# A change to a kernel

A Trainium2 kernel in Tile for eight cores. Each change is traced through the code before it is run; then its result is given, and at the end why.

## The inputs

From the reference program:

~~~python
kernel_name = 'mk_seq_preln_d1_jaxref_r8_3473b1'
~~~

The reference program's inputs, by name, type and shape, before any split over the cores:

~~~text
L0_attn_tokens: bfloat16 [16, 256, 128]
L0_attn_Wqg: bfloat16 [128, 1280]
L0_attn_Wkv: bfloat16 [128, 1280]
L0_attn_Wout: bfloat16 [1024, 128]
L0_ffn_gate_kernel: bfloat16 [128, 16]
L0_ffn_gate_bias: bfloat16 [16]
L0_ffn_w_gate: bfloat16 [16, 128, 64]
L0_ffn_w_up: bfloat16 [16, 128, 64]
L0_ffn_w_down: bfloat16 [16, 64, 128]
L0_ffn_sw_gate: bfloat16 [128, 128]
L0_ffn_sw_up: bfloat16 [128, 128]
L0_ffn_sw_down: bfloat16 [128, 128]
~~~

## The kernel

This version passes the check below.

~~~python
import numpy as np
import ml_dtypes
from concourse import mybir
F32 = mybir.dt.float32
BF = mybir.dt.bfloat16
I32 = mybir.dt.int32
AF = mybir.ActivationFunctionType
ALU = mybir.AluOpType
def input_shard_spec():
    return {"L0_attn_tokens": (("core_a", "core_b", "hbm"), None, None)}
def _consts():
    ident = np.eye(128)
    r = np.arange(128)
    blkq = np.zeros((128, 2, 16))
    blkv = np.zeros((128, 8, 16))
    for c in range(2):
        blkq[r, c, 8 * c + r // 16] = 1
    for c in range(8):
        blkv[r, c, 2 * c + r // 64] = 1
    sel = np.zeros((16, 8, 128))
    for c in range(8):
        sel[2 * c + r // 64, c, r] = 1
    a = np.concatenate([ident, blkq.reshape(128, -1), blkv.reshape(128, -1)], axis=1)
    return a.astype(ml_dtypes.bfloat16), sel.reshape(16, -1).astype(ml_dtypes.bfloat16), ident.astype(np.float32)
def kernel(tc, ins, outs):
    nc = tc.nc
    out = outs[0]
    x = ins["L0_attn_tokens"]
    ca, cs, cf = _consts()
    ca_d = nc.inline_tensor(ca, name="const_a")
    cs_d = nc.inline_tensor(cs, name="const_s")
    cf_d = nc.inline_tensor(cf, name="const_f")
    V, S, G, T, D = nc.vector, nc.scalar, nc.gpsimd, nc.tensor, nc.sync
    with (
        tc.sbuf_pool(name="const", bufs=1) as cp,
        tc.psum_pool(name="psS", bufs=2) as pS,
        tc.psum_pool(name="psA", bufs=2) as pA,
        tc.psum_pool(name="psm", bufs=2) as pm_,
    ):
        xs = [cp.tile([128, 2, 128], BF, name=f"xs{b}") for b in range(2)]
        xv = x.rearrange("b (p t) d -> p b t d", t=2)
        cst = cp.tile([128, 128 + 32 + 128], BF, name="cst")
        wkv = cp.tile([128, 16, 80], BF, name="wkv")
        wqg = cp.tile([128, 16, 80], BF, name="wqg")
        sel = cp.tile([16, 8, 128], BF, name="sel")
        idf = cp.tile([128, 128], F32, name="idf")
        wo = cp.tile([128, 8, 128], BF, name="wo")
        gk = cp.tile([128, 16], BF, name="gk")
        gb = cp.tile([128, 16], BF, name="gb")
        wg = cp.tile([128, 18, 64], BF, name="wg")
        wu = cp.tile([128, 18, 64], BF, name="wu")
        wd = cp.tile([128, 9, 128], BF, name="wd")
        D.dma_start(out=xs[0][:], in_=xv[:, 0])
        S.dma_start(out=wkv[:], in_=ins["L0_attn_Wkv"].rearrange("d (h e) -> d h e", h=16))
        D.dma_start(out=cst[:], in_=ca_d[:, :])
        S.dma_start(out=wqg[:], in_=ins["L0_attn_Wqg"].rearrange("d (h e) -> d h e", h=16))
        S.preload_act_table(AF.Silu)
        D.dma_start(out=xs[1][:], in_=xv[:, 1])
        D.dma_start(out=wo[:], in_=ins["L0_attn_Wout"].rearrange("(c p) d -> p c d", p=128))
        D.dma_start(out=sel[:], in_=cs_d[:, :].rearrange("h (c r) -> h c r", c=8))
        D.dma_start(out=idf[:], in_=cf_d[:, :])
        D.dma_start(out=gk[:], in_=ins["L0_ffn_gate_kernel"][:, :])
        D.dma_start(out=gb[:], in_=ins["L0_ffn_gate_bias"].rearrange("(o e) -> o e", o=1).to_broadcast((128, 16)))
        D.dma_start(out=wg[:, 0:16], in_=ins["L0_ffn_w_gate"].rearrange("e h m -> h e m"))
        D.dma_start(out=wu[:, 0:16], in_=ins["L0_ffn_w_up"].rearrange("e h m -> h e m"))
        D.dma_start(out=wg[:, 16:18], in_=ins["L0_ffn_sw_gate"].rearrange("h (e m) -> h e m", e=2))
        D.dma_start(out=wu[:, 16:18], in_=ins["L0_ffn_sw_up"].rearrange("h (e m) -> h e m", e=2))
        D.dma_start(out=wd[:, 0:8], in_=ins["L0_ffn_w_down"].rearrange("(c e) m d -> (e m) c d", e=2))
        D.dma_start(out=wd[:, 8], in_=ins["L0_ffn_sw_down"][:, :])
        idb = cst[:, 0:128]
        blkq = cst[:, 128:160].rearrange("p (c h) -> p c h", c=2)
        blkv = cst[:, 160:288].rearrange("p (c h) -> p c h", c=8)
        wkp = cp.tile([128, 2, 2, 4, 2, 16], BF, name="wkp")
        wvp = cp.tile([128, 16, 64], BF, name="wvp")
        wq = cp.tile([128, 16, 16], BF, name="wq")
        wgt = cp.tile([128, 16, 64], BF, name="wgt")
        gkf = cp.tile([128, 16], F32, name="gkf")
        gbf = cp.tile([128, 2, 16], F32, name="gbf")
        gs = [cp.tile([128, 2, 8], F32, name=f"gs{b}") for b in range(2)]
        mh = cp.tile([128, 2], F32, name="mh")
        G.memset(wkp[:], 0.0)
        G.memset(mh[:], -0.5)
        for b in range(2):
            G.memset(gs[b][:], -1e30)
        wkq = wkv[:].rearrange("q (c g p) e -> q c g p e", c=2, p=2)
        def prep0():
            for p in range(2):
                for c in range(2):
                    V.tensor_copy(out=wkp[:, c, p, :, p, :], in_=wkq[:, c, :, p, 0:16])
            G.tensor_copy(out=wvp[:], in_=wkv[:, :, 16:80])
            V.tensor_copy(out=wq[:], in_=wqg[:, :, 0:16])
            G.tensor_copy(out=wgt[:], in_=wqg[:, :, 16:80])
        def prep1():
            V.tensor_copy(out=gkf[:], in_=gk[:])
            for t in range(2):
                V.tensor_scalar(out=gbf[:, t], in0=gb[:], scalar1=0.5, scalar2=None, op0=ALU.add)
        def rsqrt(v, b, tag):
            y = cp.tile([128, 32], F32, name=f"{tag}y{b}")
            y3 = cp.tile([128, 32], F32, name=f"{tag}z{b}")
            a = cp.tile([128, 32], F32, name=f"{tag}a{b}")
            V.tensor_scalar(out=y[:].bitcast(I32), in0=v.bitcast(I32), scalar1=-0.5, scalar2=float(0x5F3759DF),
                            op0=ALU.mult, op1=ALU.add)
            V.tensor_tensor(out=a[:], in0=y[:], in1=v, op=ALU.mult)
            V.tensor_scalar(out=y3[:], in0=y[:], scalar1=0.375, scalar2=None, op0=ALU.mult)
            V.tensor_tensor(out=a[:], in0=a[:], in1=y[:], op=ALU.mult)
            V.scalar_tensor_tensor(out=a[:], in0=a[:], scalar=-10.0 / 3.0, in1=a[:], op0=ALU.add, op1=ALU.mult)
            V.scalar_tensor_tensor(out=y[:], in0=a[:], scalar=5.0, in1=y3[:], op0=ALU.add, op1=ALU.mult)
            return y
        def stats(src, tag):
            st = cp.tile([128, 2, 6], F32, name=tag + "st")
            mv = cp.tile([128, 2, 2], F32, name=tag + "mv")
            ve = cp.tile([128, 2], F32, name=tag + "ve")
            y = cp.tile([128, 2], F32, name=tag + "y")
            for t in range(2):
                V.bn_stats(out=st[:, t], in_=src[:, t])
            for t in range(2):
                V.bn_aggr(out=mv[:, t], in_=st[:, t])
            V.tensor_scalar(out=ve[:], in0=mv[:, :, 1], scalar1=1e-5, scalar2=None, op0=ALU.add)
            G.tensor_tensor(out=y[:], in0=ve[:], in1=mh[:], op=ALU.pow)
            return mv, y
        def normalize(src, mv, y, dst):
            for t in range(2):
                V.tensor_scalar(out=dst[:, t], in0=src[:, t], scalar1=mv[:, t, 0:1], scalar2=y[:, t : t + 1],
                                op0=ALU.subtract, op1=ALU.mult)
        fin = [cp.tile([128, 2, 128], BF, name=f"fin{b}") for b in range(2)]
        every = [cp.tile([128, 8, 256], BF, name=f"every{b}") for b in range(2)]
        def small(shape, dt, pad):
            return pm_.tile(shape, dt, name="m", padded_shape=pad)
        def big(n=4):
            return pS.tile([128, n, 256], F32, name="S", padded_shape=[128, 4, 256])
        def bcast_t(src, tag):
            tp = small([16, 256], BF, [128, 1024])
            for t in range(2):
                T.transpose(tp[:, t * 128 : (t + 1) * 128], src[:, t], idb)
            o = cp.tile([16, 256], BF, name=tag + "T")
            V.tensor_copy(out=o[:], in_=tp[:])
            return o
        def batch(b):
            def tl(shape, dt, name):
                return cp.tile(shape, dt, name=f"{name}_{b}")
            xb_ = xs[b]
            xn = tl([128, 2, 128], BF, "xn")
            mv, y = stats(xb_, f"l1{b}")
            normalize(xb_, mv, y, xn)
            yield "ln1"
            xnt = tl([128, 256], BF, "xnt")
            tp = small([128, 256], BF, [128, 1024])
            for t in range(2):
                T.transpose(tp[:, t * 128 : (t + 1) * 128], xn[:, t], idb)
            V.tensor_copy(out=xnt[:], in_=tp[:])
            yield "xnt"
            kp = big()
            for c in range(4):
                T.matmul(kp[:, c], lhsT=wkp[:, c // 2, c % 2].rearrange("q g p d -> q (g p d)"), rhs=xnt[:], start=True, stop=True)
            kt = tl([128, 2, 2, 256], BF, "kt")
            ktf = kt[:].rearrange("q c p t -> q (c p) t")
            S.copy(out=ktf, in_=kp[:])
            qp = small([128, 2, 256], F32, [128, 2, 256])
            for c in range(2):
                T.matmul(qp[:, c], lhsT=wq[:, 8 * c : 8 * c + 8].rearrange("q h d -> q (h d)"), rhs=xnt[:], start=True, stop=True)
            qt = tl([128, 2, 256], BF, "qt")
            V.tensor_copy(out=qt[:], in_=qp[:])
            q2 = tl([128, 2, 256], BF, "q2")
            k2 = tl([128, 4, 256], BF, "k2")
            G.tensor_tensor(out=q2[:], in0=qt[:], in1=qt[:], op=ALU.mult)
            V.tensor_tensor(out=k2[:], in0=ktf, in1=ktf, op=ALU.mult)
            v2 = tl([128, 8, 256], BF, "v2")
            for hf in range(2):
                vt = big()
                for c in range(4):
                    T.matmul(vt[:, c], lhsT=wvp[:, 8 * hf + 2 * c : 8 * hf + 2 * c + 2].rearrange("q p d -> q (p d)"), rhs=xnt[:], start=True, stop=True)
                S.activation(out=v2[:, 4 * hf : 4 * hf + 4], in_=vt[:], func=AF.Square)
            yield "kqv"
            nm = small([128, 2, 3, 16], F32, [128, 2, 16, 16])
            for t in range(2):
                sl = slice(t * 128, (t + 1) * 128)
                for c in range(2):
                    T.matmul(nm[:, t, 0], lhsT=q2[:, c, sl], rhs=blkq[:, c], start=c == 0, stop=c == 1)
                for c in range(4):
                    T.matmul(nm[:, t, 1], lhsT=k2[:, c, sl], rhs=blkq[:, c // 2], start=c == 0, stop=c == 3)
                for c in range(8):
                    T.matmul(nm[:, t, 2], lhsT=v2[:, c, sl], rhs=blkv[:, c], start=c == 0, stop=c == 7)
            nq = tl([128, 3, 2, 16], F32, "nq")
            V.tensor_scalar(out=nq[:], in0=nm[:].rearrange("p t k h -> p k t h"), scalar1=1e-24, scalar2=None, op0=ALU.max)
            w = rsqrt(nq[:, 2].rearrange("p t h -> p (t h)"), b, "vr")
            rk = tl([128, 2, 2, 16], F32, "rk")
            V.reciprocal(out=rk[:], in_=nq[:, 0:2])
            wv = tl([128, 2, 16], F32, "wv")
            V.tensor_tensor(out=wv[:], in0=w[:].rearrange("p (t h) -> p t h", t=2), in1=rk[:, 1], op=ALU.mult)
            rq = rk[:, 0]
            rq2 = tl([128, 2, 16], F32, "rq2")
            G.tensor_tensor(out=rq2[:], in0=rq, in1=rq, op=ALU.mult)
            yield "norms"
            vn = tl([128, 2, 16, 64], BF, "vn")
            for t in range(2):
                vp = big()
                vpf = vp[:].rearrange("p a d -> p (a d)")
                for hh in range(2):
                    T.matmul(vpf[:, hh * 512 : hh * 512 + 512], lhsT=xnt[:, t * 128 : (t + 1) * 128],
                             rhs=wvp[:, 8 * hh : 8 * hh + 8].rearrange("q p d -> q (p d)"), start=True, stop=True)
                V.tensor_tensor(out=vn[:, t], in0=vpf.rearrange("p (h d) -> p h d", d=64),
                                in1=wv[:, t, :, None].to_broadcast((128, 16, 64)), op=ALU.mult)
            yield "vn"
            tg = tl([128, 8, 256], BF, "tg")
            for hf in range(2):
                gp = big()
                for c in range(4):
                    cc = hf * 4 + c
                    T.matmul(gp[:, c], lhsT=wgt[:, 2 * cc : 2 * cc + 2].rearrange("q p d -> q (p d)"), rhs=xnt[:], start=True, stop=True)
                S.activation(out=tg[:, hf * 4 : hf * 4 + 4], in_=gp[:], func=AF.Silu)
                S.activation(out=tg[:, hf * 4 : hf * 4 + 4], in_=tg[:, hf * 4 : hf * 4 + 4], func=AF.Tanh)
                yield f"gate{hf}"
            m1 = tl([128, 8, 256], BF, "m1")
            a2 = tl([128, 8, 256], BF, "a2")
            for c in range(2):
                for hf in range(2):
                    rr = []
                    for p in range(2):
                        sps = pS.tile([128, 2, 2, 256], F32, name="S")
                        for jt in range(2):
                            for gi in range(2):
                                g = 2 * hf + gi
                                T.matmul(sps[:, gi, jt], lhsT=kt[32 * g : 32 * g + 32, c, p, jt * 128 : (jt + 1) * 128],
                                         rhs=qt[32 * g : 32 * g + 32, c], start=True, stop=True)
                        r = tl([128, 2, 2, 256], BF, f"r{c}{hf}{p}")
                        r2 = tl([128, 2, 2, 256], BF, f"r2{c}{hf}{p}")
                        S.activation(out=r[:], in_=sps[:], func=AF.Relu)
                        V.tensor_tensor(out=r2[:], in0=r[:], in1=r[:], op=ALU.mult)
                        rr.append(r2)
                    ag = pA.tile([128, 2, 256], F32, name="A")
                    for gi in range(2):
                        for jt in range(2):
                            for p in range(2):
                                h = 8 * c + 2 * (2 * hf + gi) + p
                                T.matmul(ag[64 * p : 64 * p + 64, gi], lhsT=vn[:, jt, h], rhs=rr[p][:, gi, jt],
                                         start=jt == 0, stop=jt == 1)
                    sl = slice(4 * c + 2 * hf, 4 * c + 2 * hf + 2)
                    S.activation(out=a2[:, sl], in_=ag[:], func=AF.Square)
                    V.tensor_tensor(out=m1[:, sl], in0=ag[:], in1=tg[:, sl], op=ALU.mult)
                    yield f"at{c}{hf}"
            n2 = small([128, 2, 16], F32, [128, 32, 16])
            for t in range(2):
                for c in range(8):
                    T.matmul(n2[:, t], lhsT=a2[:, c, t * 128 : (t + 1) * 128], rhs=blkv[:, c], start=c == 0, stop=c == 7)
            z = tl([128, 2, 16], F32, "z")
            V.tensor_tensor(out=z[:], in0=n2[:], in1=rq2[:], op=ALU.mult)
            zf = z[:].rearrange("p t h -> p (t h)")
            yy = rsqrt(zf, b, "zr")
            yv = yy[:].rearrange("p (t h) -> p t h", t=2)
            n = tl([128, 2, 16], F32, "n")
            V.tensor_tensor(out=n[:], in0=z[:], in1=yv, op=ALU.mult)
            S.activation(out=n[:], in_=n[:], func=AF.Tanh)
            yq = tl([128, 2, 16], F32, "yq")
            V.scalar_tensor_tensor(out=yq[:], in0=yv, scalar=1e12, in1=rq, op0=ALU.min, op1=ALU.mult)
            fb = tl([128, 2, 16], BF, "fb")
            V.tensor_tensor(out=fb[:], in0=yq[:], in1=n[:], op=ALU.mult)
            yield "f"
            fT = bcast_t(fb, f"f{b}")
            ao = tl([128, 8, 256], BF, "ao")
            for hf in range(2):
                bp = big()
                for c in range(4):
                    T.matmul(bp[:, c], lhsT=sel[:, hf * 4 + c], rhs=fT[:], start=True, stop=True)
                sl = slice(hf * 4, hf * 4 + 4)
                V.tensor_tensor(out=ao[:, sl], in0=bp[:], in1=m1[:, sl], op=ALU.mult)
            yield "ao"
            yp = small([128, 2, 128], F32, [128, 4, 128])
            for t in range(2):
                for c in range(8):
                    T.matmul(yp[:, t], lhsT=ao[:, c, t * 128 : (t + 1) * 128], rhs=wo[:, c], start=c == 0, stop=c == 7)
            x1 = tl([128, 2, 128], F32, "x1")
            V.tensor_tensor(out=x1[:], in0=yp[:], in1=xb_[:], op=ALU.add)
            yield "x1"
            x2 = tl([128, 2, 128], F32, "x2")
            mv, y = stats(x1, f"l2{b}")
            normalize(x1, mv, y, x2)
            tp = small([128, 256], F32, [128, 512])
            for t in range(2):
                T.transpose(tp[:, t * 128 : (t + 1) * 128], x2[:, t], idf[:])
            xf = tl([128, 256], F32, "x2f")
            V.tensor_copy(out=xf[:], in_=tp[:])
            xb = tl([128, 256], BF, "x2b")
            S.copy(out=xb[:], in_=tp[:])
            yield "ln2"
            lg = small([128, 2, 16], F32, [128, 32, 16])
            for t in range(2):
                T.matmul(lg[:, t], lhsT=xf[:, t * 128 : (t + 1) * 128], rhs=gkf[:], start=True, stop=True)
            th = tl([128, 2, 16], F32, "th")
            S.activation(out=th[:], in_=lg[:], func=AF.Tanh, scale=0.5)
            sc = tl([128, 2, 16], F32, "sc")
            V.scalar_tensor_tensor(out=sc[:], in0=th[:], scalar=0.5, in1=gbf[:], op0=ALU.mult, op1=ALU.add)
            e4 = sc[:].rearrange("p t (g a e) -> p (t g) a e", a=2, e=2)
            px = tl([128, 8, 2], F32, "px")
            pp = tl([128, 8, 2], F32, "pp")
            ga = tl([128, 8], F32, "ga")
            gc = tl([128, 8], F32, "gc")
            V.tensor_tensor(out=px[:], in0=e4[:, :, :, 0], in1=e4[:, :, :, 1], op=ALU.max)
            V.tensor_tensor(out=pp[:], in0=e4[:, :, :, 0], in1=e4[:, :, :, 1], op=ALU.add)
            V.tensor_tensor(out=ga[:], in0=px[:, :, 0], in1=px[:, :, 1], op=ALU.add)
            V.tensor_tensor(out=gc[:], in0=pp[:, :, 0], in1=pp[:, :, 1], op=ALU.max)
            V.tensor_tensor(out=gs[b][:, :, 0:4], in0=ga[:].rearrange("p (t g) -> p t g", t=2),
                            in1=gc[:].rearrange("p (t g) -> p t g", t=2), op=ALU.max)
            t8 = tl([128, 2, 8], F32, "t8")
            mk = tl([128, 2, 4, 4], F32, "mk")
            m8 = tl([128, 2, 8], F32, "m8")
            cm = tl([128, 2, 16], F32, "cm")
            dn = tl([128, 2], F32, "dn")
            cb = tl([128, 2, 16], BF, "cb")
            mkf = mk[:].rearrange("p t g e -> p t (g e)")
            for t in range(2):
                V.max(out=t8[:, t], in_=gs[b][:, t])
            for t in range(2):
                V.scalar_tensor_tensor(out=mk[:, t], in0=gs[b][:, t, 0:4, None].to_broadcast((128, 4, 4)), scalar=t8[:, t, 1:2],
                                       in1=sc[:, t].rearrange("p (g e) -> p g e", g=4), op0=ALU.is_ge, op1=ALU.mult)
            for t in range(2):
                V.max(out=m8[:, t], in_=mkf[:, t])
            for t in range(2):
                V.scalar_tensor_tensor(out=cm[:, t], in0=mkf[:, t], scalar=m8[:, t, 3:4], in1=mkf[:, t],
                                       op0=ALU.is_ge, op1=ALU.mult)
            V.tensor_reduce(out=dn[:], in_=m8[:, :, 0:4], op=ALU.add, axis=mybir.AxisListType.X)
            V.tensor_scalar(out=dn[:], in0=dn[:], scalar1=1e-20, scalar2=0.4, op0=ALU.add, op1=ALU.mult)
            V.reciprocal(out=dn[:], in_=dn[:])
            V.tensor_tensor(out=cb[:], in0=cm[:], in1=dn[:, :, None].to_broadcast((128, 2, 16)), op=ALU.mult)
            yield "router"
            it = tl([128, 9, 256], BF, "it")
            wgv = wg[:].rearrange("q (c e) m -> q c (e m)", e=2)
            wuv = wu[:].rearrange("q (c e) m -> q c (e m)", e=2)
            for c0 in (0, 2, 4, 6, 8):
                nn = min(2, 9 - c0)
                gu = big()
                for c in range(nn):
                    T.matmul(gu[:, c], lhsT=wgv[:, c0 + c], rhs=xb[:], start=True, stop=True)
                for c in range(nn):
                    T.matmul(gu[:, 2 + c], lhsT=wuv[:, c0 + c], rhs=xb[:], start=True, stop=True)
                sg = tl([128, 2, 256], BF, f"sg{c0}")
                S.activation(out=sg[:, 0:nn], in_=gu[:, 0:nn], func=AF.Silu)
                V.tensor_tensor(out=it[:, c0 : c0 + nn], in0=gu[:, 2 : 2 + nn], in1=sg[:, 0:nn], op=ALU.mult)
                yield f"gu{c0}"
            ct = bcast_t(cb, f"c{b}")
            for c0 in (0, 4):
                bp = big()
                for c in range(4):
                    T.matmul(bp[:, c], lhsT=sel[:, c0 + c], rhs=ct[:], start=True, stop=True)
                V.tensor_tensor(out=it[:, c0 : c0 + 4], in0=bp[:], in1=it[:, c0 : c0 + 4], op=ALU.mult)
            yield "c"
            yp = small([128, 2, 128], F32, [128, 4, 128])
            for t in range(2):
                for i, c in enumerate((8, 0, 1, 2, 3, 4, 5, 6, 7)):
                    T.matmul(yp[:, t], lhsT=it[:, c, t * 128 : (t + 1) * 128], rhs=wd[:, c], start=i == 0, stop=i == 8)
            V.tensor_tensor(out=fin[b][:], in0=yp[:], in1=x1[:], op=ALU.add)
            yield "end"
        gens = [batch(0), batch(1)]
        def run(b, upto):
            for name in gens[b]:
                if name == upto:
                    return
            raise AssertionError(upto)
        run(0, "ln1")
        prep0()
        run(0, "xnt")
        run(0, "kqv")
        run(0, "norms")
        run(1, "ln1")
        run(0, "gate0")
        run(0, "at00")
        run(1, "kqv")
        run(0, "at11")
        prep1()
        run(1, "norms")
        run(1, "gate1")
        run(0, "router")
        run(1, "at10")
        run(0, "gu8")
        run(1, "at11")
        run(0, "end")
        run(1, "end")
        groups = [list(range(8))]
        with tc.collective(replica_groups=groups, shared_outs=[e[:] for e in every], sems=2) as cc:
            for b in range(2):
                inc = cc.remote_dma_broadcast_einops(every[b][:], fin[b][:].rearrange("p t d -> p (t d)"), remote_sem=cc.sems[b],
                                               repeat="R p f -> S p R f")
                cc.wait_inc(cc.sems[b], inc, acquire=[every[b][:]])
        ov = out.rearrange("(r b) (p t) d -> b p r (t d)", b=2, t=2)
        for b in range(2):
            D.dma_start(out=ov[b], in_=every[b][:])
~~~

## The check

Each version is built for the chip and then run in the instruction-level simulator with its race detector on. The run must end, and the outputs must be finite and agree with the reference within bounds. A version can fail by a data race, a semaphore race, a deadlock, NaN or inf, wrong values, a read of memory that it has not written, or a refusal by the build. The simulator fills memory that was never written with NaN and refuses most reads of bytes that still belong to an earlier tile. Tile gives a tile its slot at its first write; tiles of one tag take their slots in the order in which the code first writes them, while other ready work may be reordered; a deadlock over slots is found when the kernel is built. The race detector takes semaphore waits and drains, with what follows from them, as order. Queue order serves between TensorE's matmuls and transposes, except in the row-tile case below; on another engine it does not order a compute instruction's write after an earlier compute instruction's read, whatever the distance. It also counts as data races, when nothing orders them, two engines on one PSUM bank and 32-partition quadrant, reads included; two matmuls from different row tiles of one tiling mode into one bank and quadrant; and two Pool instructions in which different Q7 cores both read or both write the same 16 partitions, the cores being counted from each operand's start partition. A wait on an engine's compute instruction covers its earlier compute instructions. Most reads of SBUF or PSUM bytes last written under another tensor's name are refused, padding included.

## Change 1, to the kernel above

~~~diff
--- before.py
+++ after.py
@@ -33,8 +33,8 @@
     V, S, G, T, D = nc.vector, nc.scalar, nc.gpsimd, nc.tensor, nc.sync
     with (
         tc.sbuf_pool(name="const", bufs=1) as cp,
-        tc.psum_pool(name="psS", bufs=2) as pS,
-        tc.psum_pool(name="psA", bufs=2) as pA,
+        tc.psum_pool(name="psS", bufs=3) as pS,
+        tc.psum_pool(name="psA", bufs=1) as pA,
         tc.psum_pool(name="psm", bufs=2) as pm_,
     ):
         xs = [cp.tile([128, 2, 128], BF, name=f"xs{b}") for b in range(2)]
@@ -67,6 +67,11 @@
         D.dma_start(out=wu[:, 16:18], in_=ins["L0_ffn_sw_up"].rearrange("h (e m) -> h e m", e=2))
         D.dma_start(out=wd[:, 0:8], in_=ins["L0_ffn_w_down"].rearrange("(c e) m d -> (e m) c d", e=2))
         D.dma_start(out=wd[:, 8], in_=ins["L0_ffn_sw_down"][:, :])
+        wz = cp.tile([128, 512], BF, name="wz")
+        V.memset(wz[:], 0.0)
+        warm = pA.tile([128, 512], F32, name="A")
+        for _ in range(14):
+            T.matmul(warm[:], lhsT=wz[:, 0:128], rhs=wz[:], start=True, stop=True)
         idb = cst[:, 0:128]
         blkq = cst[:, 128:160].rearrange("p (c h) -> p c h", c=2)
         blkv = cst[:, 160:288].rearrange("p (c h) -> p c h", c=8)
@@ -129,7 +134,7 @@
         def big(n=4):
             return pS.tile([128, n, 256], F32, name="S", padded_shape=[128, 4, 256])
         def bcast_t(src, tag):
-            tp = small([16, 256], BF, [128, 1024])
+            tp = small([16, 256], BF, [128, 512])
             for t in range(2):
                 T.transpose(tp[:, t * 128 : (t + 1) * 128], src[:, t], idb)
             o = cp.tile([16, 256], BF, name=tag + "T")
@@ -144,7 +149,7 @@
             normalize(xb_, mv, y, xn)
             yield "ln1"
             xnt = tl([128, 256], BF, "xnt")
-            tp = small([128, 256], BF, [128, 1024])
+            tp = small([128, 256], BF, [128, 512])
             for t in range(2):
                 T.transpose(tp[:, t * 128 : (t + 1) * 128], xn[:, t], idb)
             V.tensor_copy(out=xnt[:], in_=tp[:])
@@ -155,7 +160,7 @@
             kt = tl([128, 2, 2, 256], BF, "kt")
             ktf = kt[:].rearrange("q c p t -> q (c p) t")
             S.copy(out=ktf, in_=kp[:])
-            qp = small([128, 2, 256], F32, [128, 2, 256])
+            qp = big(2)
             for c in range(2):
                 T.matmul(qp[:, c], lhsT=wq[:, 8 * c : 8 * c + 8].rearrange("q h d -> q (h d)"), rhs=xnt[:], start=True, stop=True)
             qt = tl([128, 2, 256], BF, "qt")
@@ -171,7 +176,7 @@
                     T.matmul(vt[:, c], lhsT=wvp[:, 8 * hf + 2 * c : 8 * hf + 2 * c + 2].rearrange("q p d -> q (p d)"), rhs=xnt[:], start=True, stop=True)
                 S.activation(out=v2[:, 4 * hf : 4 * hf + 4], in_=vt[:], func=AF.Square)
             yield "kqv"
-            nm = small([128, 2, 3, 16], F32, [128, 2, 16, 16])
+            nm = small([128, 2, 3, 16], F32, [128, 2, 8, 16])
             for t in range(2):
                 sl = slice(t * 128, (t + 1) * 128)
                 for c in range(2):
@@ -186,7 +191,7 @@
             rk = tl([128, 2, 2, 16], F32, "rk")
             V.reciprocal(out=rk[:], in_=nq[:, 0:2])
             wv = tl([128, 2, 16], F32, "wv")
-            V.tensor_tensor(out=wv[:], in0=w[:].rearrange("p (t h) -> p t h", t=2), in1=rk[:, 1], op=ALU.mult)
+            hold = V.tensor_tensor(out=wv[:], in0=w[:].rearrange("p (t h) -> p t h", t=2), in1=rk[:, 1], op=ALU.mult)
             rq = rk[:, 0]
             rq2 = tl([128, 2, 16], F32, "rq2")
             G.tensor_tensor(out=rq2[:], in0=rq, in1=rq, op=ALU.mult)
@@ -196,23 +201,24 @@
                 vp = big()
                 vpf = vp[:].rearrange("p a d -> p (a d)")
                 for hh in range(2):
-                    T.matmul(vpf[:, hh * 512 : hh * 512 + 512], lhsT=xnt[:, t * 128 : (t + 1) * 128],
+                    i = T.matmul(vpf[:, hh * 512 : hh * 512 + 512], lhsT=xnt[:, t * 128 : (t + 1) * 128],
                              rhs=wvp[:, 8 * hh : 8 * hh + 8].rearrange("q p d -> q (p d)"), start=True, stop=True)
+                    if hh == 0:
+                        tc.add_manual_dep(i.ins, hold.ins.name, mybir.DependencyInfo(mybir.DependencyClass.NoSync, mybir.DependencyReason.DATA), reason="hold")
                 V.tensor_tensor(out=vn[:, t], in0=vpf.rearrange("p (h d) -> p h d", d=64),
                                 in1=wv[:, t, :, None].to_broadcast((128, 16, 64)), op=ALU.mult)
             yield "vn"
             tg = tl([128, 8, 256], BF, "tg")
-            for hf in range(2):
-                gp = big()
-                for c in range(4):
-                    cc = hf * 4 + c
-                    T.matmul(gp[:, c], lhsT=wgt[:, 2 * cc : 2 * cc + 2].rearrange("q p d -> q (p d)"), rhs=xnt[:], start=True, stop=True)
-                S.activation(out=tg[:, hf * 4 : hf * 4 + 4], in_=gp[:], func=AF.Silu)
-                S.activation(out=tg[:, hf * 4 : hf * 4 + 4], in_=tg[:, hf * 4 : hf * 4 + 4], func=AF.Tanh)
-                yield f"gate{hf}"
             m1 = tl([128, 8, 256], BF, "m1")
             a2 = tl([128, 8, 256], BF, "a2")
             for c in range(2):
+                gp = big()
+                for e in range(4):
+                    cc = c * 4 + e
+                    T.matmul(gp[:, e], lhsT=wgt[:, 2 * cc : 2 * cc + 2].rearrange("q p d -> q (p d)"), rhs=xnt[:], start=True, stop=True)
+                S.activation(out=tg[:, c * 4 : c * 4 + 4], in_=gp[:], func=AF.Silu)
+                S.activation(out=tg[:, c * 4 : c * 4 + 4], in_=tg[:, c * 4 : c * 4 + 4], func=AF.Tanh)
+                yield f"gate{c}"
                 for hf in range(2):
                     rr = []
                     for p in range(2):
@@ -235,10 +241,16 @@
                                 T.matmul(ag[64 * p : 64 * p + 64, gi], lhsT=vn[:, jt, h], rhs=rr[p][:, gi, jt],
                                          start=jt == 0, stop=jt == 1)
                     sl = slice(4 * c + 2 * hf, 4 * c + 2 * hf + 2)
-                    S.activation(out=a2[:, sl], in_=ag[:], func=AF.Square)
-                    V.tensor_tensor(out=m1[:, sl], in0=ag[:], in1=tg[:, sl], op=ALU.mult)
+                    if (b, c) == (1, 1):
+                        S.activation(out=a2[:, sl], in_=ag[:], func=AF.Square)
+                        V.tensor_tensor(out=m1[:, sl], in0=ag[:], in1=tg[:, sl], op=ALU.mult)
+                    else:
+                        agb = tl([128, 2, 256], BF, f"agb{c}{hf}")
+                        S.copy(out=agb[:], in_=ag[:])
+                        G.tensor_tensor(out=a2[:, sl], in0=agb[:], in1=agb[:], op=ALU.mult)
+                        V.tensor_tensor(out=m1[:, sl], in0=agb[:], in1=tg[:, sl], op=ALU.mult)
                     yield f"at{c}{hf}"
-            n2 = small([128, 2, 16], F32, [128, 32, 16])
+            n2 = small([128, 2, 16], F32, [128, 16, 16])
             for t in range(2):
                 for c in range(8):
                     T.matmul(n2[:, t], lhsT=a2[:, c, t * 128 : (t + 1) * 128], rhs=blkv[:, c], start=c == 0, stop=c == 7)
@@ -264,7 +276,7 @@
                 sl = slice(hf * 4, hf * 4 + 4)
                 V.tensor_tensor(out=ao[:, sl], in0=bp[:], in1=m1[:, sl], op=ALU.mult)
             yield "ao"
-            yp = small([128, 2, 128], F32, [128, 4, 128])
+            yp = small([128, 2, 128], F32, None)
             for t in range(2):
                 for c in range(8):
                     T.matmul(yp[:, t], lhsT=ao[:, c, t * 128 : (t + 1) * 128], rhs=wo[:, c], start=c == 0, stop=c == 7)
@@ -274,7 +286,7 @@
             x2 = tl([128, 2, 128], F32, "x2")
             mv, y = stats(x1, f"l2{b}")
             normalize(x1, mv, y, x2)
-            tp = small([128, 256], F32, [128, 512])
+            tp = small([128, 256], F32, None)
             for t in range(2):
                 T.transpose(tp[:, t * 128 : (t + 1) * 128], x2[:, t], idf[:])
             xf = tl([128, 256], F32, "x2f")
@@ -282,7 +294,7 @@
             xb = tl([128, 256], BF, "x2b")
             S.copy(out=xb[:], in_=tp[:])
             yield "ln2"
-            lg = small([128, 2, 16], F32, [128, 32, 16])
+            lg = small([128, 2, 16], F32, [128, 16, 16])
             for t in range(2):
                 T.matmul(lg[:, t], lhsT=xf[:, t * 128 : (t + 1) * 128], rhs=gkf[:], start=True, stop=True)
             th = tl([128, 2, 16], F32, "th")
@@ -343,7 +355,7 @@
                     T.matmul(bp[:, c], lhsT=sel[:, c0 + c], rhs=ct[:], start=True, stop=True)
                 V.tensor_tensor(out=it[:, c0 : c0 + 4], in0=bp[:], in1=it[:, c0 : c0 + 4], op=ALU.mult)
             yield "c"
-            yp = small([128, 2, 128], F32, [128, 4, 128])
+            yp = small([128, 2, 128], F32, None)
             for t in range(2):
                 for i, c in enumerate((8, 0, 1, 2, 3, 4, 5, 6, 7)):
                     T.matmul(yp[:, t], lhsT=it[:, c, t * 128 : (t + 1) * 128], rhs=wd[:, c], start=i == 0, stop=i == 8)
@@ -357,17 +369,17 @@
             raise AssertionError(upto)
         run(0, "ln1")
         prep0()
-        run(0, "xnt")
+        run(1, "ln1")
         run(0, "kqv")
         run(0, "norms")
-        run(1, "ln1")
-        run(0, "gate0")
         run(0, "at00")
         run(1, "kqv")
+        run(0, "at01")
+        run(1, "norms")
+        prep1()
         run(0, "at11")
-        prep1()
-        run(1, "norms")
-        run(1, "gate1")
+        run(0, "f")
+        run(1, "at00")
         run(0, "router")
         run(1, "at10")
         run(0, "gu8")
~~~

### Trace

**Step 1. Hunks in order.**
- Pools: psS goes from 2 to 3 slots, psA from 2 to 1, and psm stays at 2.
- New SBUF tile `wz` [128,512] bf16, a Vector memset, a PSUM tile `warm` under tag "A", and 14 matmuls into it.
- `bcast_t` and `xnt` pads go from 1024 to 512 bf16 columns.
- `qp` moves from tag "m" to tag "S" through `big(2)`.
- The `nm` pad goes from [2,16,16] to [2,8,16] fp32.
- `hold` names the `wv` multiply, and a manual NoSync edge joins the first `vp` matmul of each t to it.
- The gate loop moves inside the attention loop over `c`.
- The evacuation of `ag` changes, except for (b,c) = (1,1): `agb` is a Scalar copy, the square goes to Pool, and `m1` reads `agb`.
- The `n2`, `yp` (twice), `tp` and `lg` pads become 1 KiB or None.
- The `run` calls are reordered.

**Step 2. PSUM space.** A tag "S" tile is 4·256·4 = 4096 B, two banks, so three slots take six banks. Tag "A" is 2048 B, one bank.

For tag "m": `[128, 512]` bf16 is 1024 B, `[128, 2, 8, 16]` fp32 is 1024 B, `[128, 16, 16]` fp32 is 1024 B, `[128, 2, 128]` fp32 is 1024 B, and `[128, 256]` fp32 is 1024 B. No "m" tile exceeds 1 KiB now that `qp` (2 KiB) has left.

Two slots of 1 KiB make one bank, for a total of 8. If every slot were rounded up to a bank the total would be 9, a refusal. The passing code spells out a 2 KiB pad on each small tile, which would be needless if rounding were forced. That favours slots of the written size, but the allocator's lines are not printed, so this stays a risk and is not closed.

**Step 3. Two small tiles in one bank: is any access unordered?** The first writes alternate: `tp`(b0) slot 0, `nm`(b0) slot 1, `tp`(b1) slot 0, `nm`(b1) slot 1, `n2`(b0) slot 0, `fT`'s `tp` slot 1, and so on.

When `nm`(b0) is read by `V.tensor_scalar(out=nq[:], in0=nm[:]...`, the transposes of `tp`(b1) can be ready, because `run(1, "ln1")` is early. TensorE would then write the bank that Vector reads. The Trainium skill's page on PSUM calls this a collision at any address of the same bank and quadrant. Safety therefore needs the dependency tracking to work by bank rather than by byte. Tile's tracking is stated to serialize two engines on one bank within a tensor; whether two slots of one pool fall under that is not printed. No printed line shows a conflict left unserialized.

**Step 4. Written bits in the shared bank.** `start=True` on a matmul clears the bits of the whole bank in its quadrants, as the Trainium skill's PSUM page states. `nm`(b0) is built from q2, k2 and v2, which arrive from three engines. Could the transposes of `tp`(b1) slip in between `c == 0` and `c == 7` of the v2 sum? If they did, the sum would restart and the values would be wrong.

In code order, `run(0, "norms")` finishes before `run(1, "kqv")`, and the transposes lie behind all of `at00`. Program order keeps the groups whole. Only a pull-forward in the scheduler across tiles would break them, and bank-level tracking would hold that too. Later pairs (`n2` and `fT`, `yp` and `tp`) are chained by data within a batch. Across batches, `run` boundaries fall after whole groups, since no yield lies inside an accumulation. This is a risk, not a fault shown by the lines.

**Step 5. Warm-up.** `V.memset(wz[:], 0.0)` covers all 512 columns before the matmuls read `wz[:, 0:128]` and `wz[:]`. The output is [128,512] fp32, one bank. Nothing reads `warm`; the first `ag` takes its slot afterwards on the same engine. Both use all 128 rows, so no row tiles differ and queue order serves.

**Step 6. psA with one slot.** Per trip, `ag` is written by eight matmuls. It is read by `S.copy(out=agb[:], in_=ag[:])`, or for (1,1) by Scalar Square and Vector multiply. Its release waits on those.

For (1,1), does Vector's read need `tg[:, sl]` from an instruction behind the next `ag`? No: `tg` for c=1 is made before `at10`. The Scalar and Vector reads share a bank, as in the earlier form; tracking within one tile orders them. No cycle appears.

**Step 7. psS with three slots.** Batch 0 `kqv` writes kp, qp, vt0, vt1. vt0 takes the third slot, and vt1 needs a slot that an earlier tile has released, such as kp's after `S.copy(out=ktf...)`, which depends on nothing later. `qp` writes only [128,2,256], and `V.tensor_copy(out=qt[:], in_=qp[:])` reads exactly that, so padding is never read.

The `sps` tiles put `gi` in separate banks (2·256·4 = 2048 B), so row tiles g and g+1 never meet in one bank.

**Step 8. The hold edge.** The `vp` matmul follows `hold`, which depends on `nm` and `rsqrt`. None of those waits for `vp`, so no cycle forms. If the edge pointed the other way, `hold` would wait for the first matmuls of two `vp` tiles, and three slots leave room for both. The real data dependency of `vn` on `wv` is tracked anyway.

**Step 9. Gate move.** For c=0, `tg[:, 0:4]` is written, and the attention trips read `sl` = 0:2 and 2:4. For c=1, 4:8 is written, then 4:6 and 6:8 are read. Indices `e` and `cc` do not overwrite `c`. Every column of `tg` is written before its read.

**Step 10. Pool square.** `G.tensor_tensor(out=a2[:, sl], in0=agb[:], in1=agb[:]` works SBUF to SBUF, so Pool does not touch PSUM. All operands start at partition 0, so each core keeps its own partitions. `agb{c}{hf}_{b}` gets a name per trip. The bf16 rounding of `ag` adds about 0.4 percent before results already stored as bf16, which is small against ordinary bf16 bounds. SBUF grows by 1 KiB for `wz` and 6 KiB for six `agb` tiles.

**Step 11. Run order.** Batch 0 goes ln1, kqv, norms, at00, at01, at11, f, router, gu8, end. Batch 1 goes ln1, kqv, norms, at00, at10, at11, end. Each name lies ahead of its generator's position: `gate0` and `gate1` are passed on the way. `prep0()` precedes the first kqv, and `prep1()` precedes `run(0, "router")`, where `gkf` and `gbf` are first read.

**Step 12. Weighing.** Indices, names, order and slots hold. The riskiest new access is a TensorE write to one half of the small bank while Vector reads the other half. It rests on bank-level tracking and on code order from `run(0, "norms")` before `run(1, "kqv")`. A refusal for a ninth bank is the next danger, then wrong sums from cleared bits. The printed sizes add up to exactly eight banks, so a pass is forecast with moderate confidence.

Verdict before the run: it passes the check (chance of passing: 57 in 100).

### Result

The version was refused by the build.

~~~text
ValueError: Not enough space for pool "psm" with 4 kb per partition, max_allocated=0 in MemoryType.PSUM. There was 1 banks left
Pool allocated at kernel.py:46
~~~

## Trying a fix

Step 2 named this refusal as a risk: each 1 KiB slot of "psm" is rounded up to a 2 KiB bank. Two slots make the message's 4 kb, while six psS banks and one psA bank leave its 1 bank. One psm slot fits and keeps psS at three.

~~~diff
--- before.py
+++ after.py
@@ -36,5 +36,5 @@
         tc.psum_pool(name="psS", bufs=3) as pS,
         tc.psum_pool(name="psA", bufs=1) as pA,
-        tc.psum_pool(name="psm", bufs=2) as pm_,
+        tc.psum_pool(name="psm", bufs=1) as pm_,
     ):
         xs = [cp.tile([128, 2, 128], BF, name=f"xs{b}") for b in range(2)]
~~~

The pools now take 6 + 1 + 1 = 8 banks. Each small tile is read by instructions that need no later small tile, so one slot should bring no deadlock. What the refusal may have hidden is the manual edge between `hold` and the `vp` matmuls, whose direction the printed code does not settle, and the bf16 rounding through `agb`. A pass is likely. Chance of passing: 80 in 100.

The patched version passed the check.

The run confirms that eight whole banks fit and that one `psm` slot deadlocks nowhere; the `hold` edge and the `agb` rounding also passed, though no run tested them alone, and the patched version was not run on a chip. The patch cures the fault. It gives up the second small slot: a small tile's first write now waits for the last reads of the one before it.

## Why change 1 failed

The rule is that Tile pads each PSUM tile up to whole banks, so a `padded_shape` below 2 KiB saves nothing and a slot costs at least one bank. Before the change the pools took 4 + 2 + 2 = 8 banks. That fitted with none free, so the two banks of a third "S" slot had to come from both `psA` and `psm`.

On a chip. The build refuses this version, so no program exists and nothing reaches a chip.

The trace in hindsight. Step 2 went wrong. It computed the deciding number, "If every slot were rounded up to a bank the total would be 9, a refusal", and then set it aside because the passing code's explicit 2 KiB pads "would be needless if rounding were forced". Redundant pads prove nothing about the allocator.

Step 12 repeated the error with "exactly eight banks". Steps 3 and 4 examined two slots in one bank, a layout this version never had. Step 4 was also wrong that "bank-level tracking would hold that too": Tile's bank tracking works within a tensor, and `nm` and `tp` are two tiles, so only the order in which the matmuls are issued would keep such sums whole. The patched version has one "m" slot in a bank of its own, so its pass does not settle what two small tiles in one bank would do.

To carry over. When a change raises `bufs` in one PSUM pool and shrinks tile shapes in another to pay for it, count whole 2 KiB banks per slot against eight. A tile below one bank still costs a bank; to pay for a slot, free whole banks elsewhere, by taking slots away or by shrinking a tile past a bank boundary.
